# Softmax denominators for chunks 0 to 55 moved from TensorE products to VectorE block transposes and row sums, with the normalise and output-projection steps rescheduled

A Trainium2 kernel in raw Bass, reviewed for correctness before it was run.

## The reference

~~~python
import numpy as np
import jax
import jax.numpy as jnp
def _softmax(x, axis=-1):
    return jax.nn.softmax(x, axis=axis)
def _gelu(x):
    return jax.nn.gelu(x, approximate=True)
def _silu(x):
    return jax.nn.silu(x)
def _sigmoid(x):
    return jax.nn.sigmoid(x)
def _layernorm(x, axis=-1, eps=1e-05):
    m = jnp.mean(x, axis=axis, keepdims=True)
    v = jnp.var(x, axis=axis, keepdims=True)
    return (x - m) / jnp.sqrt(v + eps)
def _scatter_add(tgt, idx, src, axis=0):
    return tgt.at[idx].add(src)
def _segment_sum(src, seg, n):
    return jax.ops.segment_sum(src, seg, n)
kernel_name = 'mk_sandwich_d1_jaxref_r8_7b3f67'
def setup_inputs(seed: int=0):
    np.random.seed(seed)
    _w = jnp.asarray
    def _L0_attn_setup():
        import jax, jax.numpy as jnp
        import numpy as np
        B, S, D, H, HD = (2, 256, 128, 16, 64)
        key = jax.random.key(seed)
        ks = jax.random.split(key, 5)
        sc = 1.0 / np.sqrt(D)
        return {'x': jax.random.normal(ks[0], (B, S, D), jnp.float32), 'Wq': jax.random.normal(ks[1], (D, H, HD), jnp.float32) * sc, 'bq': jnp.zeros((H, HD), jnp.float32), 'Wk': jax.random.normal(ks[2], (D, H, HD), jnp.float32) * sc, 'bk': jnp.zeros((H, HD), jnp.float32), 'Wv': jax.random.normal(ks[3], (D, H, HD), jnp.float32) * sc, 'bv': jnp.zeros((H, HD), jnp.float32), 'Wo': jax.random.normal(ks[4], (H, HD, D), jnp.float32) * (1.0 / np.sqrt(H * HD)), 'bo': jnp.zeros((D,), jnp.float32)}
    _L0_attn_in = _L0_attn_setup()
    def _L0_ffn_setup():
        import jax, jax.numpy as jnp
        import numpy as np
        D_MODEL, D_FF, RANK = (128, 512, 32)
        B, S = (4, 512)
        key = jax.random.key(seed)
        ks = jax.random.split(key, 7)
        return {'x': jax.random.normal(ks[0], (B, S, D_MODEL), dtype=jnp.float32), 'U1': jax.random.normal(ks[1], (D_MODEL, RANK), dtype=jnp.float32) * 0.02, 'V1': jax.random.normal(ks[2], (RANK, D_FF), dtype=jnp.float32) * 0.02, 'b1': jnp.zeros((D_FF,), dtype=jnp.float32), 'U2': jax.random.normal(ks[3], (D_FF, RANK), dtype=jnp.float32) * 0.02, 'V2': jax.random.normal(ks[4], (RANK, D_MODEL), dtype=jnp.float32) * 0.02, 'b2': jnp.zeros((D_MODEL,), dtype=jnp.float32)}
    _L0_ffn_in = _L0_ffn_setup()
    _d = {'L0_attn_x': _L0_attn_in['x'], 'L0_attn_Wq': _L0_attn_in['Wq'], 'L0_attn_bq': _L0_attn_in['bq'], 'L0_attn_Wk': _L0_attn_in['Wk'], 'L0_attn_bk': _L0_attn_in['bk'], 'L0_attn_Wv': _L0_attn_in['Wv'], 'L0_attn_bv': _L0_attn_in['bv'], 'L0_attn_Wo': _L0_attn_in['Wo'], 'L0_attn_bo': _L0_attn_in['bo'], 'L0_ffn_U1': _L0_ffn_in['U1'], 'L0_ffn_V1': _L0_ffn_in['V1'], 'L0_ffn_b1': _L0_ffn_in['b1'], 'L0_ffn_U2': _L0_ffn_in['U2'], 'L0_ffn_V2': _L0_ffn_in['V2'], 'L0_ffn_b2': _L0_ffn_in['b2']}
    _x0 = _d['L0_attn_x']
    _d['L0_attn_x'] = jax.random.normal(jax.random.fold_in(jax.random.key(seed), 1), (2, 2048, 128), dtype=_x0.dtype)
    del _x0
    return _d
def reference(L0_attn_x, L0_attn_Wq, L0_attn_bq, L0_attn_Wk, L0_attn_bk, L0_attn_Wv, L0_attn_bv, L0_attn_Wo, L0_attn_bo, L0_ffn_U1, L0_ffn_V1, L0_ffn_b1, L0_ffn_U2, L0_ffn_V2, L0_ffn_b2):
    def _L0_attn_ref(x, Wq, bq, Wk, bk, Wv, bv, Wo, bo):
        import jax, jax.numpy as jnp
        import numpy as np
        B, S, D, H, HD = (2, 256, 128, 16, 64)
        q = jnp.einsum('bsd,dhk->bshk', x, Wq) + bq
        k = jnp.einsum('bsd,dhk->bshk', x, Wk) + bk
        v = jnp.einsum('bsd,dhk->bshk', x, Wv) + bv
        depth = q.shape[-1]
        q = q / jnp.sqrt(jnp.asarray(depth, q.dtype))
        attn = jnp.einsum('bqhd,bkhd->bhqk', q, k)
        attn = jax.nn.softmax(attn, axis=-1)
        out = jnp.einsum('bhqk,bkhd->bqhd', attn, v)
        return jnp.einsum('bqhd,hdm->bqm', out, Wo) + bo
    def _L0_ffn_ref(x, U1, V1, b1, U2, V2, b2):
        import jax, jax.numpy as jnp
        import numpy as np
        D_MODEL, D_FF, RANK = (128, 512, 32)
        B, S = (4, 512)
        P = jnp.einsum('bsd,dr->bsr', x, U1)
        H = jax.nn.gelu(jnp.einsum('bsr,rf->bsf', P, V1) + b1)
        Q = jnp.einsum('bsf,fr->bsr', H, U2)
        return jnp.einsum('bsr,rd->bsd', Q, V2) + b2
    x = L0_attn_x
    x = x + _layernorm(_L0_attn_ref(_layernorm(x, axis=-1), L0_attn_Wq, L0_attn_bq, L0_attn_Wk, L0_attn_bk, L0_attn_Wv, L0_attn_bv, L0_attn_Wo, L0_attn_bo), axis=-1)
    x = x + _layernorm(_L0_ffn_ref(_layernorm(x, axis=-1), L0_ffn_U1, L0_ffn_V1, L0_ffn_b1, L0_ffn_U2, L0_ffn_V2, L0_ffn_b2), axis=-1)
    return x
_drawn_inputs = setup_inputs
def setup_inputs(seed=0):
    import zlib
    import numpy as np
    out = dict(_drawn_inputs(seed))
    spreads = {'L0_attn_bq': (0.0, 0.269),
     'L0_attn_bk': (0.0, 0.8),
     'L0_attn_bv': (0.0, 0.1),
     'L0_attn_bo': (0.0, 0.1),
     'L0_ffn_b1': (0.0, 0.408),
     'L0_ffn_b2': (0.0, 0.1)}
    factors = {'L0_ffn_U1': 8.0, 'L0_ffn_V1': 8.0, 'L0_ffn_U2': 3.36, 'L0_ffn_V2': 2.795}
    for name, (base, spread) in spreads.items():
        noise = np.random.default_rng([zlib.crc32(name.encode()), seed]).standard_normal(out[name].shape)
        drawn = base * np.exp(spread * noise) if base else spread * noise
        out[name] = jnp.asarray(drawn.astype(out[name].dtype))
    for name, factor in factors.items():
        out[name] = (out[name] * factor).astype(out[name].dtype)
    return out
~~~

## The kernel before

This version passed the check below.

Parts that the change does not touch are left out, as marked.

~~~python
import concourse.bass as bass
from concourse import mybir
from contextlib import ExitStack
F32 = mybir.dt.float32
F32R = mybir.dt.float32r
ALU = mybir.AluOpType
ACT = mybir.ActivationFunctionType
AX = mybir.AxisListType
P = 128
B, S, D = 2, 2048, 128
H, HD = 16, 64
FF, RANK = 512, 32
EPS = 1e-5
PAIRS = H // 2
T = S // P
CH = 512
NC = S // CH
TC = CH // P
SCALE = float(HD) ** -0.5
UNITS = PAIRS * B
CHUNKS = UNITS * NC
STEPS = CHUNKS * T
DOUBLES = STEPS // 2
PER_CHUNK = T // 2
RING = 8
Q_RING = 4
SHARE, GROUP = 192, 4
LAST_SHARE = 384
LEAD = 22
BACK = 2 * P
ADDS = T - 1
K_AT = {(0, 4): 0, (1, 0): 1, (1, 4): 2, (2, 4): 3}
V_AT = {(0, 5): (0, 4), (1, 5): (4, 4), (2, 5): (8, 4), (3, 5): (12, 4)}
MERGE_AT, L_AT, DENOM_OUT_AT, RECIP_AT, NEG_MAX_AT, NORM_AT = 2, 3, 4, 5, 4, 7
Q_AT, M_OUT_AT, M_BACK_AT = 2, 4, 5
PART_AT = {3: 0, 5: 1, 6: 2, 1: -1}
WO_AT = 1
BIAS_AT = 3
COLUMN_CHUNKS = 3
COLUMNS_AT = {8 * (CHUNKS - 2) + 3: CHUNKS - 3, 8 * (CHUNKS - 1) + 1: CHUNKS - 2}
HEADS_AT = {8 * (CHUNKS - 2) + 5: CHUNKS - 3, 8 * (CHUNKS - 1) + 2: CHUNKS - 2}
LAST_PART_AT = {0: -1, 2: 0, 4: 1, 6: 2}
WEIGHTS_AT = 2
FIRST_K_AT = {(0, 6): 0, (1, 0): 1, (1, 4): 2, (2, 4): 3}
FIRST_V_AT = {(0, 5): (0, 4), (1, 5): (4, 4), (2, 5): (8, 4), (3, 5): (12, 4)}
OWN_V_AT = {(0, 0): (4, 4), (0, 1): (8, 4), (0, 2): (12, 4)}
NG = B * NC
# ... lines 48 to 53 left out
XN = [479, 487, 495, 501, 505, 507]
XT = [480, 488, 496, 502, 507, 509]
P_AT = [487, 495, 500, 503, 508, 510]
LOW = [488, 496, 501, 504, 509, 511]
LATE_T1 = 5
CENTRE_AT = 464
FIN = 4
SPLIT = 3 * RANK
def keys_at(u, c, d):
    at = K_AT if u else FIRST_K_AT
    return (u + 1, at[c, d]) if (c, d) in at and u + 1 < UNITS else None
def keys_in(n):
    return keys_at(n // (PER_CHUNK * NC), n // PER_CHUNK % NC, n % PER_CHUNK) if n >= 0 else None
def values_at(u, c, d):
    if u == 0 and (c, d) in OWN_V_AT:
        return 0, *OWN_V_AT[c, d]
    at = V_AT if u else FIRST_V_AT
    return (u + 1, *at[c, d]) if (c, d) in at and u + 1 < UNITS else None
def projected_at(G, d):
    if d == WO_AT and 2 <= G < CHUNKS + 2 - COLUMN_CHUNKS:
        return G - 2
    return None
def ffn_at(n, stage):
    return [g for g, at in enumerate(stage) if at == n]
def spare_banks():
    out = {}
    def use(*key):
        out[key] = f"r{len(out) % 3}"
    for n in range(DOUBLES):
        G, u, c, d = n // PER_CHUNK, n // (PER_CHUNK * NC), n // PER_CHUNK % NC, n % PER_CHUNK
        for st in (2 * n + LEAD, 2 * n + LEAD + 1):
            for h in range(2 if st < STEPS else 0):
# ... lines 86 to 98 left out
        if n in HEADS_AT:
            use("Wo0", HEADS_AT[n])
            use("Wo1", HEADS_AT[n])
        if n == CENTRE_AT:
            use("U")
        for g in ffn_at(n, XT):
            use("xT", g)
        for g in ffn_at(n, P_AT):
            use("p", g)
        if d == L_AT and 0 < G <= CHUNKS - COLUMN_CHUNKS:
            use("L", G - 1)
        if n in COLUMNS_AT:
            use("L", COLUMNS_AT[n])
    order = [("xT", 6), ("L", CHUNKS - 1), ("Wo0", CHUNKS - 1), ("Wo1", CHUNKS - 1), ("q", 0), ("p", 6), ("z", 0), ("q", 1), ("z", 1),
             ("q", 2), ("z", 2), ("q", 3), ("xT", 7), ("z", 3), ("p", 7), ("q", 4), ("z", 4), ("q", 5), ("z", 5), ("q", 6), ("z", 6),
             ("q", 7), ("z", 7)]
    for k, key in enumerate(order):
        out[key] = ("r0", "r1", "r2", "o")[k % 4]
    return out
SPARE = spare_banks()
def build(nc, x, Wq, bq, Wk, bk, Wv, bv, Wo, bo, U1, V1, b1, U2, V2, b2, out):
# ... lines 120 to 130 left out
    with ctx:
        def sb(name, shape, dt=F32):
            return ctx.enter_context(nc.sbuf_tensor(name, shape, dt))
# ... lines 134 to 145 left out
        kd_hi = sb("kd_hi", [P, 2, S], F32R)
        kd_lo = sb("kd_lo", [P, 2, S], F32R)
        q_hi = sb("q_hi", [P, Q_RING, CH], F32R)
        q_lo = sb("q_lo", [P, Q_RING, CH], F32R)
        v_sb = sb("v_sb", [P, 2, T, P])
        probs = sb("probs", [P, RING, 2, CH])
        total = sb("total", [P, 2, 2, CH])
        denom = sb("denom", [P, 2, CH])
        denom_4 = sb("denom_4", [P, CH // 2])
        denom_col = sb("denom_col", [P, CH // HD])
        o_sb = sb("o_sb", [P, 2, CH])
        max_part = sb("max_part", [P, 2, 2, TC, NC])
        neg_max = sb("neg_max", [P, 2, 32])
        neg_rows = sb("neg_rows", [P, 2, 32])
        part_sum = sb("part_sum", [P, T // GROUP, LAST_SHARE])
        ln_stats = sb("ln_stats", [P, 4 + NG, TC, 6])
        ln_mv = sb("ln_mv", [P, 4 + NG, TC, 2])
        ln_rstd = sb("ln_rstd", [P, 4 + NG, TC])
        ln_shift = sb("ln_shift", [P, 4 + NG, TC])
# ... lines 165 to 182 left out
        m_dram = nc.dram_tensor("m_scratch", (2, 2 * TC, P), F32, kind="Internal").ap()
        denom_dram = nc.dram_tensor("denom_scratch", (2, CH), F32, kind="Internal").ap()
        def psum(name, shape):
            return ctx.enter_context(nc.psum_tensor(name, shape, F32))
        score_ps = [psum(f"score_ps{n}", [P, 2, CH]) for n in range(2)]
        spare_ps = psum("spare_ps", [P, 3, CH])
        o_ps = psum("o_ps", [P, CH])
        bank = {"s00": score_ps[0][:, 0, :], "s01": score_ps[0][:, 1, :], "s10": score_ps[1][:, 0, :],
                "s11": score_ps[1][:, 1, :], "r0": spare_ps[:, 0, :], "r1": spare_ps[:, 1, :], "r2": spare_ps[:, 2, :],
                "o": o_ps[:]}
        names = """half_ready ident_ready const_ready x_in0 x_in1 x_in2 x_in3 x_in4 x_in5 x_in6 x_in7 bo_in
            eps_added minus_mean stats_done mv_done rstd_done xn_done
            xnT_ps_ready xnT_done first_copied first_split w_in0 w_in1 k_ps q_ps v_ps k_hi_done key_done diff_done kd_hi_done q_hi_done k_split q_split v_done
            m_out m_dma0 m_dma1 seed_done score_ready exp_done pv_done sum_done part_done merge_done tile_added denom_ps_ready
            denom_copied col_dma recip_done scratch_dma recip_col_done y_half denom_dma o_copied o_norm_done wo_ps_ready y_done max_ready max_done
            neg_max_done neg_rows_done seed2_done bias_in bias_scaled bias_ps bias_done""".split()
        s = {n: ctx.enter_context(nc.semaphore(n)) for n in names}
        x_in = [s[f"x_in{g}"] for g in range(NG)]
        w_in = [s["w_in0"], s["w_in1"]]
        m_dma = [s["m_dma0"], s["m_dma1"]]
        W_DMA_N = 6 * 16
        f_names = """v1_high v1_split f_low f_u1_ps f_u1 f_wst f_wmv f_wc f_ep1 f_nm1 f_ep2 f_ep3 ffn_w_in g_in0 g_in1 f_st1 f_mv1 f_rs1 f_t1 f_yn_late f_x1 f_x1_late f_st2 f_mv2
            f_rs2 f_xn f_xT_ps f_xT f_p_ps f_p f_h_ps f_h f_q_ps f_q f_z_ps f_z f_st3 f_mv3 f_rs3 f_zn f_out f_out_late
            out_dma0 out_dma1 out_dma2 out_dma3""".split()
        f = {n: ctx.enter_context(nc.semaphore(n)) for n in f_names}
        g_in = [f["g_in0"], f["g_in1"]]
        out_dma = [f[f"out_dma{j}"] for j in range(4)]
        FFN_W_N = 16 * (3 + 3 + 1 + 1 + FF // P + 1)
# ... lines 211 to 215 left out
        H_BANKS = ["s00", "s01", "s10", "s11"]
# ... lines 217 to 236 left out
        FIRST_XT_BANK = ["o", "s10"] * 2 + ["o"] * 4
        FIRST_K_BANK = ["s11", "r2"] * 2
        FIRST_Q_BANK = ["r2", "s11"]
        FIRST_V_BANK = "s10"
        FIRST_LATE_X = {13: 4, 15: 5, 17: 6, 18: 7}
        FIRST_MAX_BANKS = [("r0", "r1"), ("s00", "s01")] * (T // 2 + 1) + [("s10", "s11"), ("r0", "r1"), ("o", "r2"), ("r0", "r1")]
# ... lines 243 to 247 left out
        class Pe:
# ... lines 249 to 251 left out
            def take(self, name, kind, n):
# ... lines 253 to 258 left out
                elif was == "Q" and k < 2:
                    pe.wait_ge(s["first_copied"], k + 1)
                elif was == "K":
                    pe.wait_ge(s["diff_done"], k + 1)
                elif was == "Q":
                    pe.wait_ge(s["q_split"], k - 1)
                elif was == "V":
                    pe.wait_ge(s["v_done"], k)
                elif was == "L":
                    pe.wait_ge(s["denom_copied"], k + 1)
                elif was == "Wo":
                    pe.wait_ge(s["y_done"], k + 1)
                elif was == "max":
                    pe.wait_ge(s["max_done"], k + 1)
                elif was == "o":
                    pe.wait_ge(s["o_copied"], k + 1)
                elif was == "exp":
                    pe.wait_ge(s["exp_done"], k + 1)
                elif was == "bias":
# ... lines 278 to 285 left out
                return bank[name]
            def project_k(self, u, c, name=None):
                pe, b, slot = self.pe, u % B, u // B % 2
                ps = self.take(name or SPARE["K", u * NC + c], "K", u * NC + c)
# ... lines 290 to 296 left out
                last.then_inc(s["k_ps"], 1)
            def project_q(self, G, name=None):
                u, c = G // NC, G % NC
                b, slot = u % B, u // B % 2
# ... lines 301 to 304 left out
                last.then_inc(s["q_ps"], 1)
            def project_v(self, u, t0, nt, name=None):
                b, slot, at = u % B, u // B % 2, u * T + t0
                ps = self.take(name or SPARE["V", at], "V", at + nt)
# ... lines 309 to 459 left out
        def pe_program(pe):
# ... lines 461 to 486 left out
            for n in range(DOUBLES):
# ... lines 488 to 506 left out
                if n == CENTRE_AT:
                    me.centre()
                for g in ffn_at(n, XT):
                    me.xn_columns(g)
                for g in ffn_at(n, P_AT):
                    me.low_rank(g)
                if n:
                    me.values(2 * n - 2)
                    me.values(2 * n - 1)
                if d == L_AT and 0 < G <= CHUNKS - COLUMN_CHUNKS:
                    me.denominators(G - 1)
                if n in COLUMNS_AT:
                    me.column_denominators(COLUMNS_AT[n])
            for k in range(FF // P):
                me.user[H_BANKS[k]] = "exp", STEPS - 2 + k // 2
            me.values(STEPS - 2)
            me.hidden(0)
            me.values(STEPS - 1)
            me.xn_columns(6)
# ... lines 526 to 552 left out
            me.outputs(7)
        def act_k(act, u, c, name=None):
            n = u * NC + c
            ps = bank[name or SPARE["K", n]]
# ... lines 557 to 568 left out
        def act_k_high(act, u, c):
# ... lines 570 to 573 left out
            nc.scalar.activation(kd_hi[:, u % B, c * CH:(c + 1) * CH], key_diff[:], ACT.Copy).then_inc(s["kd_hi_done"], 1)
        def act_v(act, u, t0, nt, name=None):
            at = u * T + t0
            act.wait_ge(s["v_ps"], at + nt)
            if u >= 2 and t0 == 0:
                act.wait_ge(s["pv_done"], (u - 1) * NC * T)
            nc.scalar.activation(v_sb[:, u % B, t0:t0 + nt, :].rearrange("p t n -> p (t n)"), bank[name or SPARE["V", at]][:, 0:nt * P],
                                 ACT.Copy).then_inc(s["v_done"], nt)
        def act_q(act, G, name=None):
            ps = bank[name or SPARE["Q", G]]
            act.wait_ge(s["q_ps"], G + 1)
# ... lines 585 to 588 left out
        def act_seed(act, st):
            G = st // T
            if st == 0:
                act.wait_ge(s["max_done"], 2 * (T + 2))
            elif st == 1:
                act.wait_ge(s["max_done"], 2 * (T + 3))
            else:
                act.wait_ge(s["exp_done"], st - 1)
            act.wait_ge(m_dma[G % 2], 16 * (G // 2 + 1))
            nc.scalar.activation(score_ps[st % 2][:], m_all[:], ACT.Copy).then_inc(s["seed_done"], 1)
        def act_exp(act, st):
            act.wait_ge(s["score_ready"], st + 1)
            if st >= RING:
                was = st - RING
                G, kt = was // T, was % T
                act.wait_ge(s["pv_done"], was + 1)
                act.wait_ge(s["sum_done"], G * ADDS + max(kt, 1))
                act.wait_ge(s["part_done"], was // GROUP + 1)
            nc.scalar.activation(probs[:, st % RING], score_ps[st % 2][:], ACT.Exp, scale=SCALE).then_inc(s["exp_done"], 1)
        def act_o(act, G):
            act.wait_ge(s["pv_done"], (G + 1) * T)
            if G >= 2:
                act.wait_ge(s["wo_ps_ready"], G - 1)
            nc.scalar.activation(o_sb[:, G % 2], o_ps[:], ACT.Copy).then_inc(s["o_copied"], 1)
        def act_denom(act, G):
            act.wait_ge(s["denom_ps_ready"], G + 1)
            if G:
                act.wait_ge(s["col_dma"], 16 * G)
            nc.scalar.activation(denom_4[:], bank[SPARE["L", G]][:, 0:CH // 2], ACT.Copy).then_inc(s["denom_copied"], 1)
        def act_t1(act, g):
            act.wait_ge(f["f_rs1"], g + 1)
            for t in range(TC):
                nc.scalar.activation(y_acc[:, g * TC + t, :], y_acc[:, g * TC + t, :], ACT.Identity,
                                     bias=ln_shift[:, g % 2, t:t + 1], scale=ln_rstd[:, g % 2, t:t + 1]).then_inc(f["f_t1"], 1)
        def act_xn_columns(act, g):
            if g == 0:
                act.wait_ge(f["ffn_w_in"], FFN_W_N)
# ... lines 626 to 642 left out
        def act_second_rank(act, g):
            act.wait_ge(f["f_q_ps"], g + 1)
            if g >= 2:
                act.wait_ge(f["f_z_ps"], g - 1)
            nc.scalar.activation(q_parts[:, g % 2, :], bank[SPARE["q", g]], ACT.Copy).then_inc(f["f_q"], 1)
        def act_x(act, g):
            act.wait_ge(s["rstd_done"], g + 1)
# ... lines 650 to 656 left out
        def act_copy_q(act, c, name):
            nc.scalar.activation(q_parts[:, c, :], bank[name], ACT.Identity, bias=b_qk[:, 0, 0:1]).then_inc(s["first_copied"], 1)
        def act_program(act):
            weights(act, 0)
# ... lines 661 to 686 left out
            for n in range(DOUBLES):
# ... lines 688 to 701 left out
                for g in ffn_at(n, T1):
                    if g < LATE_T1:
                        act_t1(act, g)
                for g in ffn_at(n, XT):
                    act_xn_columns(act, g)
                for g in ffn_at(n, P_AT):
                    act_low_rank(act, g)
                if d == 0 and G:
                    act_o(act, G - 1)
                if d == L_AT and 0 < G <= CHUNKS - COLUMN_CHUNKS:
                    act_denom(act, G - 1)
            nc.scalar.activation(first_gelu[:], b1c[:, 0:1], ACT.Gelu_apprx_tanh)
            act_hidden(act, 0)
            act_o(act, CHUNKS - 1)
            act_xn_columns(act, 6)
            act_hidden(act, 1)
            act_second_rank(act, 0)
            act_low_rank(act, 6)
            act_hidden(act, 2)
# ... lines 721 to 755 left out
        def dve_max(dve, n, h):
            G, qt, kc = max_step(n)
            dve.wait_ge(s["max_ready"], n + 1)
            if n % T == 0 and h == 0 and G >= 2:
                dve.wait_ge(s["neg_max_done"], G - 1)
            nc.vector.reduce_max(max_part[:, G % 2, h, qt, kc:kc + 1], bank[max_bank(n, h)], AX.X).then_inc(s["max_done"], 1)
        def dve_seed(dve, st):
            G = st // T
            dve.wait_ge(s["exp_done"], st - 1)
            dve.wait_ge(m_dma[G % 2], 16 * (G // 2 + 1))
            nc.vector.tensor_scalar(score_ps[st % 2][:], m_all[:], 1.0, None, ALU.mult).then_inc(s["seed2_done"], 1)
        def dve_neg_max(dve, G):
            dve.wait_ge(s["max_done"], 2 * T * (G + 1))
            if G == 0:
                dve.wait_ge(s["const_ready"], 3)
# ... lines 771 to 773 left out
            if G >= 2:
                dve.wait_ge(s["m_out"], 64 * (G - 1))
            nc.vector.transpose(neg_rows[:, G % 2, :], neg_max[:, G % 2, :]).then_inc(s["neg_rows_done"], 1)
        def dve_k(dve, u, c, name=None):
            n = u * NC + c
            ps = bank[name or SPARE["K", n]]
# ... lines 780 to 784 left out
            ins.then_inc(s["diff_done"], 1)
        def dve_q(dve, G, name=None):
            ps = bank[name or SPARE["Q", G]]
            dve.wait_ge(s["q_hi_done"], G + 1)
            nc.vector.scalar_tensor_tensor(q_lo[:, G % Q_RING, :], ps, b_qk[:, G // (B * NC) % 2, 0:1],
                                           q_hi[:, G % Q_RING, :].bitcast(F32), ALU.add, ALU.subtract).then_inc(s["q_split"], 1)
        def dve_part(dve, k):
            G = k // (T // GROUP)
            dve.wait_ge(s["exp_done"], (k + 1) * GROUP)
            if k % (T // GROUP) == 0 and k:
                dve.wait_ge(s["merge_done"], G)
            at = k * GROUP % RING
            nc.vector.tensor_reduce(part_sum[:, k % (T // GROUP), 0:share(G)],
                                    probs[:, at:at + GROUP, 0, 0:share(G)].rearrange("p r n -> p n r"),
                                    AX.X, ALU.add).then_inc(s["part_done"], 1)
        def dve_merge(dve, G):
            parts = T // GROUP - (G == CHUNKS - 1)
            dve.wait_ge(s["part_done"], G * (T // GROUP) + parts)
            if G >= 2:
                dve.wait_ge(s["denom_ps_ready"], G - 1)
            nc.vector.tensor_reduce(total[:, G % 2, 0, 0:share(G)], part_sum[:, 0:parts, 0:share(G)].rearrange("p g n -> p n g"),
                                    AX.X, ALU.add).then_inc(s["merge_done"], 1)
        def dve_last_tiles(dve):
            G = CHUNKS - 1
            so_far = total[:, G % 2, 0, 0:LAST_SHARE]
            for k in range(GROUP):
                st = STEPS - GROUP + k
                if k == 0:
                    dve.wait_ge(s["merge_done"], CHUNKS)
                else:
                    dve.wait_ge(s["tile_added"], k)
                dve.wait_ge(s["exp_done"], st + 1)
                nc.vector.tensor_tensor(so_far, so_far, probs[:, st % RING, 0, 0:LAST_SHARE], ALU.add).then_inc(s["tile_added"], 1)
        def dve_recip(dve, G):
            dve.wait_ge(s["col_dma"], 16 * (G + 1))
            nc.vector.reciprocal(denom_col[:], denom_col[:]).then_inc(s["recip_done"], 1)
        def norm(eng, G):
            eng.wait_ge(s["denom_dma"], 32 * (G + 1))
            eng.wait_ge(s["o_copied"], G + 1)
            eng.tensor_tensor(o_sb[:, G % 2], o_sb[:, G % 2], denom[:, G % 2], ALU.mult).then_inc(s["o_norm_done"], 1)
        def dve_y(dve, G):
            dve.wait_ge(s["wo_ps_ready"], G + 1)
            g = G // NC % B * NC + G % NC
            part = y_acc[:, g * TC:(g + 1) * TC, :]
            so_far = part
            if G < B * NC:
                dve.wait_ge(s["bias_done"], 1)
                dve.wait_ge(s["xn_done"], TC * (g + 1))
                so_far = bo_sb[:].unsqueeze(1).to_broadcast([P, TC, D])
            nc.vector.tensor_tensor(part, bank[SPARE["Wo", G]].rearrange("p (t n) -> p t n", t=TC), so_far, ALU.add).then_inc(s["y_done"], 1)
        def x1_tile(g):
            return y_acc[:, g * TC:(g + 1) * TC, :]
        def rows_of(tile):
            return [tile[:, t, :] for t in range(TC)]
        def dve_st1(dve, g):
            dve.wait_ge(s["y_done"], (PAIRS * B - B + g // NC) * NC + g % NC + 1)
            if g >= 2:
                dve.wait_ge(f["f_rs1"], g - 1)
            statistics(dve, rows_of(x1_tile(g)), g % 2, f["f_st1"], f["f_mv1"], g)
        def dve_centre(dve):
            dve.wait_ge(f["ffn_w_in"], FFN_W_N)
            dve.wait_ge(f["f_u1_ps"], 1)
            nc.vector.scalar_tensor_tensor(u1[:], bank[SPARE["U",]][:, 0:SPLIT], -1.0 / D, u1[:], ALU.mult, ALU.add).then_inc(f["f_u1"], 1)
        def dve_centre_last(dve):
            weights2 = [v2[:], b2r[:]]
            for k in range(2):
                nc.vector.bn_stats(w_stats[:, k, :], weights2[k]).then_inc(f["f_wst"], 1)
            dve.wait_ge(f["f_wst"], 2)
            for k in range(2):
                nc.vector.bn_aggr(w_mv[:, k, :], w_stats[:, k, :]).then_inc(f["f_wmv"], 1)
            dve.wait_ge(f["f_wmv"], 2)
            for k in range(2):
                nc.vector.tensor_scalar(weights2[k], weights2[k], w_mv[:, k, 0:1], None, ALU.subtract).then_inc(f["f_wc"], 1)
        def dve_t1(dve, g):
            normalise(dve, rows_of(x1_tile(g)), rows_of(x1_tile(g)), g % 2, f["f_mv1"], f["f_rs1"], f["f_yn_late"], g)
        def dve_x1(dve, g):
            dve.wait_ge(f["f_yn_late"], TC * (g - LATE_T1 + 1))
            dve.wait_ge(g_in[g % 2], 16 * (g // 2 + 1))
            nc.vector.tensor_tensor(x1_tile(g), x1_tile(g), xg[:, g % 2], ALU.add).then_inc(f["f_x1_late"], 1)
        def dve_st2(dve, g):
            if g < NG - 1:
# ... lines 866 to 871 left out
        def dve_xn(dve, g):
            dve.wait_ge(f["f_rs2"], g + 1)
            if g >= 2:
                dve.wait_ge(f["f_xT_ps"], g - 1)
            nc.vector.tensor_tensor(xn[:, g % 2], x1_tile(g), over_rows(ln_rstd[:, 2 + g % 2, :]), ALU.mult).then_inc(f["f_xn"], 1)
        def dve_low(dve, g):
            if g == 0:
                dve.wait_ge(f["v1_high"], 1)
                nc.vector.tensor_tensor(v1_third, v1_f32[2 * RANK:SPLIT], v1_third.bitcast(F32), ALU.subtract).then_inc(f["v1_split"], 2)
            dve.wait_ge(f["f_p"], g + 1)
            nc.vector.tensor_tensor(pT_low[g], bank[SPARE["p", g]][RANK:2 * RANK, :], pT_low[g].bitcast(F32),
                                    ALU.subtract).then_inc(f["f_low"], 1)
        def dve_z(dve, g):
# ... lines 885 to 887 left out
            nc.vector.tensor_tensor(z_tile(g), bank[SPARE["z", g]].rearrange("p (t d) -> p t d", t=TC),
                                    b2r[:].unsqueeze(1).to_broadcast([P, TC, D]), ALU.add).then_inc(f["f_z"], 1)
            dve.wait_ge(f["f_z"], g + 1)
            statistics(dve, rows_of(z_tile(g)), 4 + g, f["f_st3"], f["f_mv3"], g)
        def dve_out(dve, g):
            z = z_tile(g)
            dve.wait_ge(f["f_rs3"], g + 1)
            for t in range(TC):
                nc.vector.scalar_tensor_tensor(z[:, t, :], z[:, t, :], ln_rstd[:, 4 + g, t:t + 1], x1_tile(g)[:, t, :],
                                               ALU.mult, ALU.add).then_inc(f["f_out_late"], 1)
        def dve_columns(dve, G):
            dve.wait_ge(s["denom_ps_ready"], G + 1)
            nc.vector.reciprocal(recip_col[:, G % 2, :], bank[SPARE["L", G]][:, 0:2 * TC]).then_inc(s["denom_copied"], 1)
        def dve_head_y(dve, G):
            dve.wait_ge(s["denom_copied"], G + 1)
            dve.wait_ge(s["wo_ps_ready"], G + 1)
            first = (G - (CHUNKS - COLUMN_CHUNKS)) * TC
            for h in range(2):
                if h:
                    dve.wait_ge(s["y_half"], first + TC)
                for t in range(TC):
                    part = x1_tile(G // NC % B * NC + G % NC)[:, t, :]
                    ins = nc.vector.scalar_tensor_tensor(part, bank[SPARE[f"Wo{h}", G]][:, t * D:(t + 1) * D],
                                                         recip_col[:, G % 2, h * TC + t:h * TC + t + 1], part, ALU.mult, ALU.add)
                    if h == 0:
                        ins.then_inc(s["y_half"], 1)
            ins.then_inc(s["y_done"], 1)
        def dve_program(dve):
            for g in range(NG):
# ... lines 917 to 922 left out
            for n in range(DOUBLES):
                G, u, c, d = n // PER_CHUNK, n // (PER_CHUNK * NC), n // PER_CHUNK % NC, n % PER_CHUNK
                more = 2 * n + LEAD < STEPS
                if more:
                    dve_max(dve, 2 * n + LEAD, 0)
                    dve_max(dve, 2 * n + LEAD, 1)
                for g in ffn_at(n, LOW):
                    dve_low(dve, g)
                if n - 1 in COLUMNS_AT:
                    dve_columns(dve, COLUMNS_AT[n - 1])
                if n - 1 == CENTRE_AT:
                    dve_centre(dve)
                if d == RECIP_AT and 0 < G <= CHUNKS - COLUMN_CHUNKS:
                    dve_recip(dve, G - 1)
                if more:
                    dve_max(dve, 2 * n + LEAD + 1, 0)
                    dve_max(dve, 2 * n + LEAD + 1, 1)
                if d == NEG_MAX_AT and G + 1 < CHUNKS:
                    dve_neg_max(dve, G + 1)
                if d == PER_CHUNK - 1 and G + 1 < CHUNKS:
                    dve_seed(dve, 2 * n + 3)
                if n == BIAS_AT:
# ... lines 945 to 947 left out
                part_at = LAST_PART_AT if G == CHUNKS - 1 else PART_AT
                if d in part_at and (G or part_at[d] >= 0):
                    dve_part(dve, G * (T // GROUP) + part_at[d])
                if d == (0 if G == CHUNKS - 1 else MERGE_AT) and G:
                    dve_merge(dve, G - 1)
                if keys_at(u, c, d):
                    dve_k(dve, *keys_at(u, c, d))
                if d == Q_AT and G + 2 < CHUNKS:
                    dve_q(dve, G + 2)
                if n in HEADS_AT:
                    dve_head_y(dve, HEADS_AT[n])
                for g in ffn_at(n, ST1):
                    dve_st1(dve, g)
                for g in ffn_at(n, T1):
                    if g >= LATE_T1:
                        dve_t1(dve, g)
                for g in ffn_at(n, ST2):
                    dve_st2(dve, g)
                for g in ffn_at(n, XN):
# ... lines 967 to 993 left out
        def others(tile, G):
            return tile.rearrange("p h n -> p (h n)")[:, share(G):]
        def pool_add(pool, st):
            G, kt = st // T, st % T
            if kt == 0:
                return
            pool.wait_ge(s["exp_done"], st + 1)
            if kt == 1:
                if G >= 2:
                    pool.wait_ge(s["denom_ps_ready"], G - 1)
                so_far = others(probs[:, (st - 1) % RING], G)
            else:
                pool.wait_ge(s["sum_done"], G * ADDS + kt - 1)
                so_far = others(total[:, G % 2], G)
            nc.gpsimd.tensor_tensor(others(total[:, G % 2], G), so_far, others(probs[:, st % RING], G), ALU.add).then_inc(s["sum_done"], 1)
        def first_diff(pool, c):
            pool.wait_ge(s["key_done"], c + 1)
            if c:
                pool.wait_ge(s["k_split"], c)
# ... lines 1013 to 1015 left out
        def first_low_q(pool, G):
            pool.wait_ge(s["first_copied"], G + 1)
            nc.gpsimd.tensor_tensor(q_lo[:, G, :], q_parts[:, G, :], q_hi[:, G, :].bitcast(F32), ALU.subtract).then_inc(s["first_split"], 1)
        def pool_k_low(pool, u, c):
            pool.wait_ge(s["kd_hi_done"], u * NC + c + 1)
            cols = slice(c * CH, (c + 1) * CH)
            nc.gpsimd.tensor_tensor(kd_lo[:, u % B, cols], key_diff[:], kd_hi[:, u % B, cols].bitcast(F32), ALU.subtract).then_inc(s["k_split"], 1)
        def inverse_deviation(pool, slot, mv_ready, added, rstd_ready, n):
            pool.wait_ge(mv_ready, n + 1)
            nc.gpsimd.tensor_scalar(ln_var[:, slot, :], ln_mv[:, slot, :, 1], EPS, None, ALU.add).then_inc(added, 1)
            pool.wait_ge(added, n + 1)
            nc.gpsimd.tensor_tensor(ln_rstd[:, slot, :], ln_var[:, slot, :], minus_half[:], ALU.pow).then_inc(rstd_ready, 1)
        def pool_r1(pool, g):
# ... lines 1029 to 1036 left out
            pool.wait_ge(f["f_mv1"], g + 1)
            nc.gpsimd.tensor_scalar(ln_var[:, slot, :], ln_mv[:, slot, :, 1], EPS, None, ALU.add).then_inc(f["f_ep1"], 1)
            nc.gpsimd.tensor_scalar(ln_shift[:, slot, :], ln_mv[:, slot, :, 0], -1.0, None, ALU.mult).then_inc(f["f_nm1"], 1)
            pool.wait_ge(f["f_ep1"], g + 1)
            nc.gpsimd.tensor_tensor(ln_rstd[:, slot, :], ln_var[:, slot, :], minus_half[:], ALU.pow).then_inc(f["f_nm1"], 1)
# ... lines 1042 to 1062 left out
        def pool_bias(pool):
            pool.wait_ge(s["bias_in"], 32)
            nc.gpsimd.tensor_tensor(bias_rows, bias_rows, b_v[:].unsqueeze(2).to_broadcast([P, PAIRS, D]), ALU.mult).then_inc(s["bias_scaled"], 1)
            for k, count in enumerate((4, 2, 1)):
                pool.wait_ge(s["bias_scaled"], k + 1)
                nc.gpsimd.tensor_tensor(bias_rows[:, 0:count, :], bias_rows[:, 0:count, :], bias_rows[:, count:2 * count, :],
                                        ALU.add).then_inc(s["bias_scaled"], 1)
        def pool_program(pool):
            nc.gpsimd.memset(minus_half[:], -0.5).then_inc(s["half_ready"], 1)
# ... lines 1072 to 1078 left out
            def first_rstd(g):
                slot = g
                pool.wait_ge(s["mv_done"], g + 1)
                nc.gpsimd.tensor_scalar(ln_var[:, slot, :], ln_mv[:, slot, :, 1], EPS, None, ALU.add).then_inc(s["eps_added"], 1)
                nc.gpsimd.tensor_scalar(ln_shift[:, slot, :], ln_mv[:, slot, :, 0], -1.0, None, ALU.mult).then_inc(s["minus_mean"], 1)
                pool.wait_ge(s["eps_added"], g + 1)
                nc.gpsimd.tensor_tensor(ln_rstd[:, slot, :], ln_var[:, slot, :], minus_half[:], ALU.pow).then_inc(s["minus_mean"], 1)
# ... lines 1086 to 1095 left out
                if c == 2:
                    first_rstd(5)
            first_low_q(pool, 1)
            pool_k_low(pool, 0, NC - 1)
            first_rstd(6)
            first_rstd(7)
            pool_bias(pool)
            for n in range(DOUBLES):
                G, u, c, d = n // PER_CHUNK, n // (PER_CHUNK * NC), n // PER_CHUNK % NC, n % PER_CHUNK
                if d == NORM_AT and 0 < G <= CHUNKS - COLUMN_CHUNKS:
                    norm(pool, G - 1)
                for g in ffn_at(n, X1):
                    pool_x1(pool, g)
                for g in ffn_at(n, R1):
                    pool_r1(pool, g)
                for g in ffn_at(n, R2):
                    pool_r2(pool, g)
                for st in (2 * n, 2 * n + 1):
                    pool_add(pool, st)
# ... lines 1115 to 1133 left out
        def weights(queue, i):
            if i >= 2:
# ... lines 1136 to 1138 left out
                queue.wait_ge(s["v_done"], done * TC)
                queue.wait_ge(s["wo_ps_ready"], done)
            j = i % 2
            for dst, src in ((w_qkv[:, j, 1, :], wk_v[i]), (b_qk[:, j, 1:2], bk_v[i].unsqueeze(1)),
# ... lines 1143 to 1151 left out
                sp.dma_start(m_dram[G % 2, :, b * 32:(b + 1) * 32], neg_rows[b * 32:b * 32 + 2 * TC, G % 2, :]).then_inc(s["m_out"], 16)
        def sp_m_back(sp, G):
            if G:
                sp.wait_ge(s["seed_done"], G + 1)
            if G > 1:
                sp.wait_ge(s["seed2_done"], G - 1)
            sp.wait_ge(s["m_out"], 64 * (G + 1))
            sp.dma_start(m_all[:].rearrange("p h n -> p (h n)"),
                         m_dram[G % 2].rearrange("r n -> (r n)").partition_broadcast(P)).then_inc(m_dma[G % 2], 16)
        def sp_denom_out(sp, G):
            sp.wait_ge(s["denom_copied"], G + 1)
            sp.dma_start(denom_col[:], denom_4[0:P:32, :]).then_inc(s["col_dma"], 16)
        def sp_denom_back(sp, G):
            sp.wait_ge(s["recip_done"], G + 1)
            sp.dma_start(denom_dram.rearrange("h (p n) -> (h p) n", p=HD), denom_col[:]).then_inc(s["scratch_dma"], 16)
            sp.wait_ge(s["scratch_dma"], 16 * (G + 1))
            if G >= 2:
                sp.wait_ge(s["o_norm_done"], G - 1)
            elif G == 0:
                sp.wait_ge(s["bias_ps"], 1)
            for h in range(2):
                sp.dma_start(denom[half(h), G % 2, :], denom_dram[h].partition_broadcast(HD)).then_inc(s["denom_dma"], 16)
        def sp_ffn_weights(sp):
            thirds = [slice(k * RANK, (k + 1) * RANK) for k in range(3)]
# ... lines 1176 to 1195 left out
        def sp_program(sp):
# ... lines 1197 to 1200 left out
            sp.dma_start(b_v[:], bv_v, allow_slow_non_contiguous=True).then_inc(s["bias_in"], 16)
            sp_m_out(sp, 0)
            sp_m_back(sp, 0)
            for n in range(DOUBLES):
                G, u, c, d = n // PER_CHUNK, n // (PER_CHUNK * NC), n // PER_CHUNK % NC, n % PER_CHUNK
                if u % B == 0 and c == 2 and d == WEIGHTS_AT and u // B + 1 < PAIRS:
                    weights(sp, u // B + 1)
                if n == DOUBLES - 2 * NC * PER_CHUNK:
                    sp_ffn_weights(sp)
                if d == DENOM_OUT_AT and 0 < G <= CHUNKS - COLUMN_CHUNKS:
                    sp_denom_out(sp, G - 1)
                if d == M_OUT_AT and G + 1 < CHUNKS:
                    sp_m_out(sp, G + 1)
                if d == RECIP_AT and 0 < G <= CHUNKS - COLUMN_CHUNKS:
                    sp_denom_back(sp, G - 1)
                if d == M_BACK_AT and G + 1 < CHUNKS:
                    sp_m_back(sp, G + 1)
                for g in ffn_at(n, ST1):
                    sp_x(sp, g)
            sp_x(sp, 7)
            for g in range(NG):
                sp_out(sp, g)
            for j in range(4):
# ... lines 1224 to 1240 left out
_INS = ['L0_attn_x', 'L0_attn_Wq', 'L0_attn_bq', 'L0_attn_Wk', 'L0_attn_bk', 'L0_attn_Wv', 'L0_attn_bv',
        'L0_attn_Wo', 'L0_attn_bo', 'L0_ffn_U1', 'L0_ffn_V1', 'L0_ffn_b1', 'L0_ffn_U2', 'L0_ffn_V2', 'L0_ffn_b2']
def kernel(**inputs):
# ... lines 1244 to 1249 left out
    for name in _INS:
        a = _np.ascontiguousarray(inputs[name])
        arrays[f"in_{name}"] = a
        args.append(nc.dram_tensor(f"in_{name}", a.shape, _mybir.dt.from_np(a.dtype), kind="ExternalInput").ap())
    x = arrays["in_L0_attn_x"]
    args.append(nc.dram_tensor("block_out", x.shape, _mybir.dt.from_np(x.dtype), kind="ExternalOutput").ap())
# ... lines 1256 to 1258 left out
~~~

## The change

For the first 56 of 64 chunks, the partition sum of `total` no longer uses a TensorE product, a spare PSUM bank and a ScalarE copy. VectorE transposes `total` in 32×32 blocks into the idle `q_parts`, sums each row and transposes the 128×32 result. Four small DMAs then regroup the four partition-block sums, and VectorE adds them and takes the reciprocal. The longer path gets a later normalise (d=5) and a later Wo projection (d=6), two chunks on; the last chunks keep the product path for its shorter latency.

~~~diff
--- before.py
+++ after.py
@@ -34,8 +34,10 @@
 MERGE_AT, L_AT, DENOM_OUT_AT, RECIP_AT, NEG_MAX_AT, NORM_AT = 2, 3, 4, 5, 4, 7
 Q_AT, M_OUT_AT, M_BACK_AT = 2, 4, 5
 PART_AT = {3: 0, 5: 1, 6: 2, 1: -1}
 WO_AT = 1
+TURNED = CHUNKS - 2 * NC
+TURN_AT, ROW_SUM_AT, QUARTERS_OUT_AT, QUARTERS_AT, TURNED_NORM_AT, TURNED_WO_AT = 4, 0, 1, 2, 5, 6
 BIAS_AT = 3
 COLUMN_CHUNKS = 3
 COLUMNS_AT = {8 * (CHUNKS - 2) + 3: CHUNKS - 3, 8 * (CHUNKS - 1) + 1: CHUNKS - 2}
 HEADS_AT = {8 * (CHUNKS - 2) + 5: CHUNKS - 3, 8 * (CHUNKS - 1) + 2: CHUNKS - 2}
@@ -69,11 +71,17 @@
         return 0, *OWN_V_AT[c, d]
     at = V_AT if u else FIRST_V_AT
     return (u + 1, *at[c, d]) if (c, d) in at and u + 1 < UNITS else None
 def projected_at(G, d):
-    if d == WO_AT and 2 <= G < CHUNKS + 2 - COLUMN_CHUNKS:
+    if G < 2:
+        return None
+    if d == (TURNED_WO_AT if G - 2 < TURNED else WO_AT) and G - 2 < CHUNKS - COLUMN_CHUNKS:
         return G - 2
     return None
+def by_products(G):
+    return TURNED <= G < CHUNKS - COLUMN_CHUNKS
+def by_blocks(G):
+    return 0 <= G < TURNED
 def ffn_at(n, stage):
     return [g for g, at in enumerate(stage) if at == n]
 def spare_banks():
     out = {}
@@ -104,9 +112,9 @@
         for g in ffn_at(n, XT):
             use("xT", g)
         for g in ffn_at(n, P_AT):
             use("p", g)
-        if d == L_AT and 0 < G <= CHUNKS - COLUMN_CHUNKS:
+        if d == L_AT and by_products(G - 1):
             use("L", G - 1)
         if n in COLUMNS_AT:
             use("L", COLUMNS_AT[n])
     order = [("xT", 6), ("L", CHUNKS - 1), ("Wo0", CHUNKS - 1), ("Wo1", CHUNKS - 1), ("q", 0), ("p", 6), ("z", 0), ("q", 1), ("z", 1),
@@ -151,8 +159,11 @@
         probs = sb("probs", [P, RING, 2, CH])
         total = sb("total", [P, 2, 2, CH])
         denom = sb("denom", [P, 2, CH])
         denom_4 = sb("denom_4", [P, CH // 2])
+        row_sum = sb("row_sum", [P, 32])
+        row_turned = sb("row_turned", [P, 32])
+        denom_quarters = sb("denom_quarters", [P, P // 32, 2 * TC])
         denom_col = sb("denom_col", [P, CH // HD])
         o_sb = sb("o_sb", [P, 2, CH])
         max_part = sb("max_part", [P, 2, 2, TC, NC])
         neg_max = sb("neg_max", [P, 2, 32])
@@ -193,9 +204,9 @@
         names = """half_ready ident_ready const_ready x_in0 x_in1 x_in2 x_in3 x_in4 x_in5 x_in6 x_in7 bo_in
             eps_added minus_mean stats_done mv_done rstd_done xn_done
             xnT_ps_ready xnT_done first_copied first_split w_in0 w_in1 k_ps q_ps v_ps k_hi_done key_done diff_done kd_hi_done q_hi_done k_split q_split v_done
             m_out m_dma0 m_dma1 seed_done score_ready exp_done pv_done sum_done part_done merge_done tile_added denom_ps_ready
-            denom_copied col_dma recip_done scratch_dma recip_col_done y_half denom_dma o_copied o_norm_done wo_ps_ready y_done max_ready max_done
+            denom_copied col_dma recip_done scratch_dma recip_col_done sums_turned rows_summed rows_turned quarters_in quarters_added y_half denom_dma o_copied o_norm_done wo_ps_ready y_done max_ready max_done
             neg_max_done neg_rows_done seed2_done bias_in bias_scaled bias_ps bias_done""".split()
         s = {n: ctx.enter_context(nc.semaphore(n)) for n in names}
         x_in = [s[f"x_in{g}"] for g in range(NG)]
         w_in = [s["w_in0"], s["w_in1"]]
@@ -264,9 +275,9 @@
                     pe.wait_ge(s["q_split"], k - 1)
                 elif was == "V":
                     pe.wait_ge(s["v_done"], k)
                 elif was == "L":
-                    pe.wait_ge(s["denom_copied"], k + 1)
+                    pe.wait_ge(s["denom_copied"], k + 1 - TURNED)
                 elif was == "Wo":
                     pe.wait_ge(s["y_done"], k + 1)
                 elif was == "max":
                     pe.wait_ge(s["max_done"], k + 1)
@@ -512,9 +523,9 @@
                     me.low_rank(g)
                 if n:
                     me.values(2 * n - 2)
                     me.values(2 * n - 1)
-                if d == L_AT and 0 < G <= CHUNKS - COLUMN_CHUNKS:
+                if d == L_AT and by_products(G - 1):
                     me.denominators(G - 1)
                 if n in COLUMNS_AT:
                     me.column_denominators(COLUMNS_AT[n])
             for k in range(FF // P):
@@ -610,11 +621,11 @@
             if G >= 2:
                 act.wait_ge(s["wo_ps_ready"], G - 1)
             nc.scalar.activation(o_sb[:, G % 2], o_ps[:], ACT.Copy).then_inc(s["o_copied"], 1)
         def act_denom(act, G):
-            act.wait_ge(s["denom_ps_ready"], G + 1)
-            if G:
-                act.wait_ge(s["col_dma"], 16 * G)
+            act.wait_ge(s["denom_ps_ready"], G + 1 - TURNED)
+            if G > TURNED:
+                act.wait_ge(s["col_dma"], 16 * (G - TURNED))
             nc.scalar.activation(denom_4[:], bank[SPARE["L", G]][:, 0:CH // 2], ACT.Copy).then_inc(s["denom_copied"], 1)
         def act_t1(act, g):
             act.wait_ge(f["f_rs1"], g + 1)
             for t in range(TC):
@@ -707,9 +718,9 @@
                 for g in ffn_at(n, P_AT):
                     act_low_rank(act, g)
                 if d == 0 and G:
                     act_o(act, G - 1)
-                if d == L_AT and 0 < G <= CHUNKS - COLUMN_CHUNKS:
+                if d == L_AT and by_products(G - 1):
                     act_denom(act, G - 1)
             nc.scalar.activation(first_gelu[:], b1c[:, 0:1], ACT.Gelu_apprx_tanh)
             act_hidden(act, 0)
             act_o(act, CHUNKS - 1)
@@ -796,13 +807,43 @@
             at = k * GROUP % RING
             nc.vector.tensor_reduce(part_sum[:, k % (T // GROUP), 0:share(G)],
                                     probs[:, at:at + GROUP, 0, 0:share(G)].rearrange("p r n -> p n r"),
                                     AX.X, ALU.add).then_inc(s["part_done"], 1)
+        def total_taken(eng, G):
+            if by_blocks(G):
+                eng.wait_ge(s["sums_turned"], G + 1)
+            else:
+                eng.wait_ge(s["denom_ps_ready"], G + 1 - TURNED)
+        def dve_turn(dve, G):
+            dve.wait_ge(s["sum_done"], (G + 1) * ADDS)
+            dve.wait_ge(s["merge_done"], G + 1)
+            if G:
+                dve.wait_ge(s["rows_summed"], G)
+            else:
+                dve.wait_ge(s["first_split"], 2)
+            nc.vector.transpose(q_parts[:].rearrange("p c n -> p (c n)"),
+                                total[:, G % 2].rearrange("p h n -> p (h n)")).then_inc(s["sums_turned"], 1)
+        def dve_row_sums(dve, G):
+            dve.wait_ge(s["sums_turned"], G + 1)
+            if G:
+                dve.wait_ge(s["rows_turned"], G)
+            nc.vector.tensor_reduce(row_sum[:], q_parts[:].rearrange("p c (b i) -> p (c b) i", i=32), AX.X, ALU.add).then_inc(s["rows_summed"], 1)
+            dve.wait_ge(s["rows_summed"], G + 1)
+            if G:
+                dve.wait_ge(s["quarters_in"], 64 * G)
+            nc.vector.transpose(row_turned[:], row_sum[:]).then_inc(s["rows_turned"], 1)
+        def dve_quarters(dve, G):
+            dve.wait_ge(s["quarters_in"], 64 * (G + 1))
+            if G:
+                dve.wait_ge(s["scratch_dma"], 16 * G)
+            nc.vector.tensor_reduce(denom_col[:], denom_quarters[:].rearrange("p a k -> p k a"), AX.X, ALU.add).then_inc(s["quarters_added"], 1)
+            dve.wait_ge(s["quarters_added"], G + 1)
+            nc.vector.reciprocal(denom_col[:], denom_col[:]).then_inc(s["recip_done"], 1)
         def dve_merge(dve, G):
             parts = T // GROUP - (G == CHUNKS - 1)
             dve.wait_ge(s["part_done"], G * (T // GROUP) + parts)
             if G >= 2:
-                dve.wait_ge(s["denom_ps_ready"], G - 1)
+                total_taken(dve, G - 2)
             nc.vector.tensor_reduce(total[:, G % 2, 0, 0:share(G)], part_sum[:, 0:parts, 0:share(G)].rearrange("p g n -> p n g"),
                                     AX.X, ALU.add).then_inc(s["merge_done"], 1)
         def dve_last_tiles(dve):
             G = CHUNKS - 1
@@ -815,9 +856,9 @@
                     dve.wait_ge(s["tile_added"], k)
                 dve.wait_ge(s["exp_done"], st + 1)
                 nc.vector.tensor_tensor(so_far, so_far, probs[:, st % RING, 0, 0:LAST_SHARE], ALU.add).then_inc(s["tile_added"], 1)
         def dve_recip(dve, G):
-            dve.wait_ge(s["col_dma"], 16 * (G + 1))
+            dve.wait_ge(s["col_dma"], 16 * (G + 1 - TURNED))
             nc.vector.reciprocal(denom_col[:], denom_col[:]).then_inc(s["recip_done"], 1)
         def norm(eng, G):
             eng.wait_ge(s["denom_dma"], 32 * (G + 1))
             eng.wait_ge(s["o_copied"], G + 1)
@@ -895,12 +936,12 @@
             for t in range(TC):
                 nc.vector.scalar_tensor_tensor(z[:, t, :], z[:, t, :], ln_rstd[:, 4 + g, t:t + 1], x1_tile(g)[:, t, :],
                                                ALU.mult, ALU.add).then_inc(f["f_out_late"], 1)
         def dve_columns(dve, G):
-            dve.wait_ge(s["denom_ps_ready"], G + 1)
+            dve.wait_ge(s["denom_ps_ready"], G + 1 - TURNED)
             nc.vector.reciprocal(recip_col[:, G % 2, :], bank[SPARE["L", G]][:, 0:2 * TC]).then_inc(s["denom_copied"], 1)
         def dve_head_y(dve, G):
-            dve.wait_ge(s["denom_copied"], G + 1)
+            dve.wait_ge(s["denom_copied"], G + 1 - TURNED)
             dve.wait_ge(s["wo_ps_ready"], G + 1)
             first = (G - (CHUNKS - COLUMN_CHUNKS)) * TC
             for h in range(2):
                 if h:
@@ -931,9 +972,11 @@
                 if n - 1 in COLUMNS_AT:
                     dve_columns(dve, COLUMNS_AT[n - 1])
                 if n - 1 == CENTRE_AT:
                     dve_centre(dve)
-                if d == RECIP_AT and 0 < G <= CHUNKS - COLUMN_CHUNKS:
+                if d == QUARTERS_AT and by_blocks(G - 2):
+                    dve_quarters(dve, G - 2)
+                if d == RECIP_AT and by_products(G - 1):
                     dve_recip(dve, G - 1)
                 if more:
                     dve_max(dve, 2 * n + LEAD + 1, 0)
                     dve_max(dve, 2 * n + LEAD + 1, 1)
@@ -953,8 +996,12 @@
                 if keys_at(u, c, d):
                     dve_k(dve, *keys_at(u, c, d))
                 if d == Q_AT and G + 2 < CHUNKS:
                     dve_q(dve, G + 2)
+                if d == TURN_AT and by_blocks(G - 1):
+                    dve_turn(dve, G - 1)
+                if d == ROW_SUM_AT and by_blocks(G - 2):
+                    dve_row_sums(dve, G - 2)
                 if n in HEADS_AT:
                     dve_head_y(dve, HEADS_AT[n])
                 for g in ffn_at(n, ST1):
                     dve_st1(dve, g)
@@ -999,9 +1046,9 @@
                 return
             pool.wait_ge(s["exp_done"], st + 1)
             if kt == 1:
                 if G >= 2:
-                    pool.wait_ge(s["denom_ps_ready"], G - 1)
+                    total_taken(pool, G - 2)
                 so_far = others(probs[:, (st - 1) % RING], G)
             else:
                 pool.wait_ge(s["sum_done"], G * ADDS + kt - 1)
                 so_far = others(total[:, G % 2], G)
@@ -1101,9 +1148,11 @@
             first_rstd(7)
             pool_bias(pool)
             for n in range(DOUBLES):
                 G, u, c, d = n // PER_CHUNK, n // (PER_CHUNK * NC), n // PER_CHUNK % NC, n % PER_CHUNK
-                if d == NORM_AT and 0 < G <= CHUNKS - COLUMN_CHUNKS:
+                if d == TURNED_NORM_AT and by_blocks(G - 2):
+                    norm(pool, G - 2)
+                if d == NORM_AT and by_products(G - 1):
                     norm(pool, G - 1)
                 for g in ffn_at(n, X1):
                     pool_x1(pool, g)
                 for g in ffn_at(n, R1):
@@ -1157,10 +1206,17 @@
                 sp.wait_ge(s["seed2_done"], G - 1)
             sp.wait_ge(s["m_out"], 64 * (G + 1))
             sp.dma_start(m_all[:].rearrange("p h n -> p (h n)"),
                          m_dram[G % 2].rearrange("r n -> (r n)").partition_broadcast(P)).then_inc(m_dma[G % 2], 16)
+        def sp_quarters(sp, G):
+            sp.wait_ge(s["rows_turned"], G + 1)
+            if G:
+                sp.wait_ge(s["quarters_added"], G)
+            for a in range(P // 32):
+                sp.dma_start(denom_quarters[:, a, :], row_turned[a * 32:(a + 1) * 32, :]).then_inc(s["quarters_in"], 16)
         def sp_denom_out(sp, G):
-            sp.wait_ge(s["denom_copied"], G + 1)
+            sp.wait_ge(s["denom_copied"], G + 1 - TURNED)
+            sp.wait_ge(s["scratch_dma"], 16 * G)
             sp.dma_start(denom_col[:], denom_4[0:P:32, :]).then_inc(s["col_dma"], 16)
         def sp_denom_back(sp, G):
             sp.wait_ge(s["recip_done"], G + 1)
             sp.dma_start(denom_dram.rearrange("h (p n) -> (h p) n", p=HD), denom_col[:]).then_inc(s["scratch_dma"], 16)
@@ -1206,13 +1262,17 @@
                 if u % B == 0 and c == 2 and d == WEIGHTS_AT and u // B + 1 < PAIRS:
                     weights(sp, u // B + 1)
                 if n == DOUBLES - 2 * NC * PER_CHUNK:
                     sp_ffn_weights(sp)
-                if d == DENOM_OUT_AT and 0 < G <= CHUNKS - COLUMN_CHUNKS:
+                if d == QUARTERS_OUT_AT and by_blocks(G - 2):
+                    sp_quarters(sp, G - 2)
+                if d == QUARTERS_AT and by_blocks(G - 2):
+                    sp_denom_back(sp, G - 2)
+                if d == DENOM_OUT_AT and by_products(G - 1):
                     sp_denom_out(sp, G - 1)
                 if d == M_OUT_AT and G + 1 < CHUNKS:
                     sp_m_out(sp, G + 1)
-                if d == RECIP_AT and 0 < G <= CHUNKS - COLUMN_CHUNKS:
+                if d == RECIP_AT and by_products(G - 1):
                     sp_denom_back(sp, G - 1)
                 if d == M_BACK_AT and G + 1 < CHUNKS:
                     sp_m_back(sp, G + 1)
                 for g in ffn_at(n, ST1):
~~~

## The check

The check is the build for the chip, then a run in the instruction-level simulator with its race detector on. The run must end, and the outputs must be finite and agree with the reference within bounds. The ways it can end:

A. it passes
B. a data race: two accesses to the same memory (SBUF, PSUM or DRAM) that nothing orders, a PSUM bank conflict among them
C. a semaphore race: a wait that different increments can meet, or an increment or clear that is not ordered with a wait and can change what the wait sees
D. deadlock or hang: instructions wait on each other for ever, whether the build finds the cycle, the simulator stops, or the run times out
E. NaN or inf turns up in an output or on the way
F. wrong values: finite, but they differ from the reference by more than the check allows
G. a read of memory that was never written or still holds another tile's data, or an access out of bounds
H. the build refuses the kernel: no space, an operand or instruction that the hardware rules do not allow, or a check of the builder such as low-precision accumulation
I. the chip stops the program with an error

## The review, before the run

**Layout.** The block transpose gives `q_parts[32a+i, 32k+j] = total[32a+j, 32k+i]`. The row sum over 32 leaves `row_sum[32a+i, k]`. The second transpose leaves `row_turned[32a+k, i]`, the partial sum for flat column 32k+i. Each DMA from [32,32] to [128,8] keeps flat order, so `denom_quarters[p,a,m]` belongs to column 8p+m. That is the order `sp_denom_back` expects. The old `denom_col` load already reshaped in the same way. Safe.

**`total`.** `dve_turn` waits `sum_done` at 15(G+1) and `merge_done` at G+1. Its next writers use `total_taken(…, G - 2)`, which waits `sums_turned` for blocks and the rebased `denom_ps_ready` for G−2 ≥ 56. Safe.

**`q_parts`.** The first turn waits `first_split` 2, and later turns wait `rows_summed` G. The last read is at n=456, and `act_second_rank` writes only after the loop. A hidden alias is possible but nothing shown suggests one.

**`row_sum`, `row_turned`, `denom_quarters`, `denom_col`.** These are guarded by `rows_turned`, `quarters_in` 64·G, `quarters_added` G and `scratch_dma` 16·G. All four DMAs are needed for each multiple of 64, and the next four follow a wait on the previous total. Safe.

**Rebased counts.** `denom_ps_ready`, `denom_copied` and `col_dma` now start at chunk 56, and every visible wait subtracts `TURNED`. `recip_done` and `o_norm_done` stay in chunk order across the switch: 55 at chunk 57 d=2 and d=5, 56 at chunk 57 d=5 and d=7.

**Deadlock.**
- `act_o(G)` at chunk G+1 d=0 needs Wo(G−2), now at chunk G d=6. That is earlier.
- `weights` at chunk 4u+2 d=2 appears to need Wo(4u−1), at chunk 4u+1 d=6. That is also earlier.
- Removing 56 "L" uses only shifts the bank rotation, and `take` still waits by recorded user.
- The path turn, row sums, quarters, back, norm, Wo is in program order on every engine.

**`denom_dram`, the least trusted place.** This is one DRAM buffer. `sp_denom_back(G)` writes it after waiting only for `recip_done` G+1. Its `o_norm_done` G−1 wait comes after the write and protects `denom`, not the scratch. So something must order the broadcast reads of chunk G−1 before the write of chunk G.

- Before the change, Wo(G−1) at chunk G+1 d=1 waited for norm(G−1), hence for `denom_dma`. On TensorE it preceded denominators(G) at d=3, which led to `recip_done`. Ordered.
- Inside the block phase, Wo(G−1) at chunk G+1 d=6 precedes TensorE's max products at chunk G+2 d=2. `dve_max` waits for those before `dve_quarters(G)`. Ordered.
- At the switch, G−1=55 and G=56. The reads of 55 are issued at SP n=458. The write of 56 is issued at SP n=461, after `recip_done` 57.
- That chain runs through denominators(56) at n=459, `act_denom`, `sp_denom_out`, and `dve_recip` at n=461.
- The only waiter on `denom_dma` 32·56 is norm(55), on GpSimd at n=461. Its only consumer is Wo(55) on TensorE at n=462, which is too late.
- GpSimd's later `sum_done` increments reach ScalarE only at step 930 (n≈465). The `scratch_dma` waits cover the write of 55, not the two broadcasts that read it.

Nothing therefore orders the chunk-55 broadcast reads against the chunk-56 scratch write. The Trainium skill's DMA page says sharing a queue does not order DMAs and that the completion semaphore is the ordering available. The gap of about three doubles probably keeps the values right, but a detector based on ordering should report the pair.

**Numerics and build.** The sums are fp32 and positive. The new tiles take 384 bytes per partition, and five semaphores are added. Low risk.

Chances: A 0.31, B 0.51, C 0.07, D 0.04, E 0.01, F 0.02, G 0.01, H 0.02, I 0.01.

Forecast: B

## The result

The version failed with a data race.

~~~text
RaceCondition: Single-core race (core 0)
WRITE(denom_scratch) without proper synchronization with prior op READ(denom_scratch) that updates denom_dma to 1776, but this WRITE only waited on denom_dma >= 1760. Both are SDMA packets (numbered per (queue, engine) ring, over the whole run, in the order their producers registered them): prior is packets on HWDGE queue of SP (qSPDynamicHW) engines 0,1,2,3,4,5,6,7,8,9,10,11,12,13,14,15 (#746 on engine 0); current is packets on HWDGE queue of SP (qSPDynamicHW) engines 0,1,2,3,4,5,6,7,8,9,10,11,12,13,14,15 (#753 on engine 0): the two DMAs spray these bytes over their engines differently (or th [cut]
Prior Instruction I-1385 :  SP DMACopy wait:S[o_norm_done]>=54 out=[dt.float32@denom_set+512:[[1024, 64], [1, 512]]] in=[dt.float32@denom_scratch_set:[[0, 64], [1, 512]]] queue=qSPDynamicHW mode=Copy oob_is_err=True cce_op=AluOpType.bypass single_packet=False ant_dge_precooked=False  update:S[denom_dma]+=16
Current Instruction I-1397 :  SP DMACopy wait:S[recip_done]>=57 out=[dt.float32@denom_scratch_set:[[8, 128], [1, 8]]] in=[dt.float32@denom_col_set:[[8, 128], [1, 8]]] queue=qSPDynamicHW mode=Copy oob_is_err=True cce_op=AluOpType.bypass single_packet=False ant_dge_precooked=True  update:S[scratch_dma]+=16
~~~

## The repair

A later version passed the same check. Against the failing version:

~~~diff
--- before.py
+++ after.py
@@ -1213,18 +1213,19 @@
                 sp.wait_ge(s["quarters_added"], G)
             for a in range(P // 32):
                 sp.dma_start(denom_quarters[:, a, :], row_turned[a * 32:(a + 1) * 32, :]).then_inc(s["quarters_in"], 16)
         def sp_denom_out(sp, G):
             sp.wait_ge(s["denom_copied"], G + 1 - TURNED)
             sp.wait_ge(s["scratch_dma"], 16 * G)
             sp.dma_start(denom_col[:], denom_4[0:P:32, :]).then_inc(s["col_dma"], 16)
         def sp_denom_back(sp, G):
             sp.wait_ge(s["recip_done"], G + 1)
+            sp.wait_ge(s["denom_dma"], 32 * G)
             sp.dma_start(denom_dram.rearrange("h (p n) -> (h p) n", p=HD), denom_col[:]).then_inc(s["scratch_dma"], 16)
             sp.wait_ge(s["scratch_dma"], 16 * (G + 1))
             if G >= 2:
                 sp.wait_ge(s["o_norm_done"], G - 1)
             elif G == 0:
                 sp.wait_ge(s["bias_ps"], 1)
             for h in range(2):
                 sp.dma_start(denom[half(h), G % 2, :], denom_dram[h].partition_broadcast(HD)).then_inc(s["denom_dma"], 16)
         def sp_ffn_weights(sp):
~~~

## Why

The fault is that nothing orders a rewrite of `denom_dram` behind the last broadcast that reads it, at the place where the schedule changes from the block path to the product path. `denom_dram` is a single scratch with no second slot. `sp_denom_back(G)` writes it after only `sp.wait_ge(s["recip_done"], G + 1)`. Its `o_norm_done` wait stands after that write and guards `denom`. Neither line was changed. The change moved the steps that used to supply the order from elsewhere.

The tool's numbers identify the pair. Each chunk adds 32 to `denom_dma`.
- The prior read waited `o_norm_done>=54`, which is G − 1 for G = 55. It writes `denom_set+512`, slot 1, and takes `denom_dma` from 1760 to 1776. It is the h = 0 broadcast of chunk 55.
- The current write waited `recip_done>=57`, so it is chunk 56's. It knows only `denom_dma >= 1760`, which is 32·55, the count for chunk 54.

Before the change, Wo(G−1) ran on TensorE at chunk G+1, d = 1, and denominators(G) at d = 3. Wo needs the normalised `o_sb`, and `norm` waits `denom_dma`. So the path through `denominators`, `act_denom`, `sp_denom_out` and `dve_recip` to `recip_done` carried chunk G−1's broadcasts with it.

After the change, with `TURNED` = 64 − 8 = 56:
- SP issues chunk 55's broadcasts at chunk 57, d = 2, n = 458.
- TensorE runs denominators(56) at d = `L_AT` = 3, n = 459.
- SP reaches the chunk-56 write at d = `RECIP_AT` = 5, n = 461.
- GpSimd runs norm(55) at `TURNED_NORM_AT` = 5, and TensorE runs Wo(55) at `TURNED_WO_AT` = 6, n = 462.

Wo(55) now comes after denominators(56), so the path to `recip_done` 57 misses norm(55). The latest Wo ahead of denominators(56) is Wo(54), at chunk 56, d = 6. It depends on norm(54), which waited for exactly 1760. That is the value in the message.

Both DMAs are on SP's queue. Issue order there does not finish the earlier read, and the tool gives the order no credit: its message, which is cut short, says that the two spray the bytes over their engines differently.

The pair is confined to the switch. From chunk 57 on, Wo(G−1) is back at d = 1, ahead of denominators(G). Inside the block phase, Wo(G−1) at chunk G+1, d = 6 comes well ahead of the write at chunk G+2, d = 2. The link from there to `recip_done` runs partly through left-out TensorE lines.

The repair is one line: `sp.wait_ge(s["denom_dma"], 32 * G)` before the scratch write. For G = 56 it is 1792, reachable only when both chunk-55 broadcasts and all earlier ones have landed, since chunk 56's are not yet issued. It cures the race for every G rather than silencing the check. It cannot deadlock by itself, because SP waits only on DMAs that it has already issued. The rest of the change, including the transposes, the `quarters_in` counts and the rebased `- TURNED` waits, stays as it was in a version that passes.

The evidence does not settle whether any simulated value was wrong, nor how long the new wait stalls SP. Moving norm(55) and Wo(55) ahead of denominators(56) might also restore the order (not run).

## On a chip

It could do harm on a chip: a broadcast still reading chunk 55's reciprocals could pick up chunk 56's, and `norm` would scale `o_sb` by the wrong denominators with no error raised. This rests on the Trainium skill's DMA page, which says nothing orders DMAs across the 16 engines and that the completion semaphore is the ordering available. About three doubles of work separate the two, so it would probably be rare; no chip run is shown.

## The review in hindsight

The review forecast B and named the buffer, the two DMAs, the chunks and the missing semaphore.

The deciding step was to check the hand-over between the paths on its own: "At the switch, G−1=55 and G=56." It put SP n = 458, TensorE n = 459, SP n = 461 and TensorE n = 462 side by side and saw that Wo(55) comes too late to feed `recip_done` 57. It also noted that the `o_norm_done` wait "comes after the write and protects `denom`, not the scratch", and that `scratch_dma` covers the write of chunk 55 and not its readers.

It took Wo's wait for `norm` from the data flow, since that line is left out. The 1760 in the message agrees with it.

## What to carry to other kernels

When a change reschedules part of a loop, look for buffers whose reuse was ordered only through some other engine's later step, and trace that chain again for the first trip on the new path and for both sides of a switch between paths. For a single DRAM scratch that is written and then read by DMAs, wait on the readers' completion semaphore, at the full count of every reader issued so far, before the next write. Being on the same queue does not replace that wait where the two DMAs spray the bytes over their engines differently, and a wait placed after the write guards something else.
